# A change to a kernel

A Trainium2 kernel in raw Bass. Each change is traced through the code before it is run; then its result is given, and at the end why.

## The inputs

The reference program's inputs, by name, type and shape:

~~~text
x: float32 [6250, 64]
src: int32 [206250]
dst: int32 [206250]
edge_attr_32: float32 [206250, 32]
L0_gnn_W1: float32 [160, 64]
L0_gnn_b1: float32 [64]
L0_gnn_W2: float32 [64, 64]
L0_gnn_b2: float32 [64]
L0_gnn_Wa1: float32 [160, 64]
L0_gnn_ba1: float32 [64]
L0_gnn_Wa2: float32 [64, 1]
L0_gnn_ba2: float32 [1]
L0_gnn_Wu1: float32 [128, 64]
L0_gnn_bu1: float32 [64]
L0_gnn_Wu2: float32 [64, 64]
L0_gnn_bu2: float32 [64]
~~~

## The kernel

This version passes the check below. Parts that the changes do not touch are left out, as marked.

~~~python
import concourse.bass as bass
from concourse import mybir
# ... lines 3 to 16 stand in the diff
    H2 = 2 * U
    U1 = U + 1
    TG = EDGE_TILES
    GE = TG * P
    NG = -(-C // GE)
    LAST = NG - 1
    TQ = 4
# ... lines 24 to 30 stand in the diff
    NBT = 4
    NB = NT // NBT
    NPAIR = (NT + 1) // 2
    UT = 8
    UB = NT // UT
    RING = 6
# ... lines 37 to 43 stand in the diff
    p_tab = nc.dram_tensor("p_tab", (N, H2), F32).ap()
    q_tab = nc.dram_tensor("q_tab", (N, H2), F32).ap()
    ctx = ExitStack()
    with ctx:
        def sb(name, shape, dt=F32):
            return ctx.enter_context(nc.sbuf_tensor(name, shape, dt))
        def sem(name):
            return ctx.enter_context(nc.semaphore(name))
        def flat(t):
            return t[:].rearrange("p a b -> p (a b)")
        ident = sb("ident", [P, P])
        iota = sb("iota", [P, P])
        row_no = sb("row_no", [P, 1])
        ones = sb("ones", [P, P])
        tile0 = sb("tile0", [P, NT])
        mask = sb("mask", [P, TL])
# ... lines 60 to 65 stand in the diff
        wu1d = sb("wu1d", [P, P])
        wu1a = sb("wu1a", [U, U])
        wu2d = sb("wu2d", [P, P])
        bu1c = sb("bu1c", [P, 1])
        bu2b = sb("bu2b", [P, D])
# ... lines 71 to 82 stand in the diff
        wsum = sb("wsum", [P, 2])
        zp = sb("zp", [P, 1])
# ... lines 85 to 87 left out
        bad1 = sb("bad1", [1, 4])
        flag = sb("flag", [1, 1], I32)
# ... lines 90 to 102 stand in the diff
        lgb = sb("lgb", [P, 4 * TG])
# ... lines 104 to 113 left out
        zall = sb("zall", [P, 1])
# ... lines 115 to 142 stand in the diff
        (base_ok, baseB_done, baseB_ok, var_ok, hn_ok, hT_done, h_ok, p_done, p_act, p_dve, q_done, q_ok) = (
            sem(n) for n in ("base_ok", "baseB_done", "baseB_ok", "var_ok", "hn_ok", "hT_done", "h_ok",
                             "p_done", "p_act", "p_dve", "q_done", "q_ok"))
        row_st = [sem(f"row_st{i}") for i in range(RING)]
        ef_ld = [sem("ef_ld0"), sem("ef_ld1")]
        src_ld = [sem("src_ld0"), sem("src_ld1")]
# ... lines 149 to 155 stand in the diff
        (w_ok, wm_ok, v_ok, part_done, acc_ok, ref_ok) = (
            sem(n) for n in ("w_ok", "wm_ok", "v_ok", "part_done", "acc_ok", "ref_ok"))
        (bad_ok, misfit_ok, flag_ok) = (sem(n) for n in ("bad_ok", "misfit_ok", "flag_ok"))
        (ws_ok, zp_ok, refx_ok, scaled_ok, zall_done, zall_ok, rz_ok) = (
            sem(n) for n in ("ws_ok", "zp_ok", "refx_ok", "scaled_ok", "zall_done", "zall_ok", "rz_ok"))
# ... lines 161 to 170 left out
        def wait(eng, s, n):
            if not (isinstance(n, int) and n <= 0):
                eng.wait_ge(s, n)
# ... lines 174 to 180 left out
        def rows_of(b):
            return P if b < UB else U
# ... lines 183 to 191 left out
        def is_last(g):
            return isinstance(g, int) and g == LAST
        def following(g):
# ... lines 195 to 215 stand in the diff
        out_t = out[0:(NT - 1) * P, :].rearrange("(t p) d -> p t d", p=P)
# ... lines 217 to 219 left out
        def _(sp):
            for h in (0, 2):
                t0, t1 = PIECES[h][0], min(PIECES[h][1], NT - 1)
# ... lines 223 to 238 stand in the diff
            sp.dma_start(w2e[U:U1, :], b2[None, :]).then_inc(w_ld2, 16)
            for j in range(2):
                half = slice(j * D, (j + 1) * D)
                sp.dma_start(bu1c[half, :], bu1[:, None]).then_inc(w_ld2, 16)
            sp.dma_start(b_q[:, 0:U], b1[None, :].broadcast_to([P, U])).then_inc(w_ld2, 16)
# ... lines 244 to 250 stand in the diff
                sp.dma_start(wu2d[half, half], Wu2).then_inc(w_ld2, 16)
            def store_rows(tab, tab_t, b, i):
                if b < NB:
                    sp.dma_start(tab_t[:, b * NBT:(b + 1) * NBT, :], rows[:, i % RING, :, :]).then_inc(row_st[i % RING], 16)
                else:
                    sp.dma_start(tab[(NT - 1) * P:N, :], rows[0:LT, i % RING, 0, :]).then_inc(row_st[i % RING], 16)
            for b in range(NB + 1):
# ... lines 258 to 283 stand in the diff
                if b < UB:
                    sp.dma_start(out_t[:, b * UT:(b + 1) * UT, :], y[:, b % 2, :, :]).then_inc(out_st[b % 2], 16)
# ... lines 286 to 290 left out
        def _(pool):
# ... lines 292 to 295 left out
            nc.gpsimd.memset(mask[:], 0.0).then_inc(zeroed, 1)
# ... lines 297 to 302 stand in the diff
            nc.gpsimd.affine_select(out=ident[:], in_=ident[:], compare_op=ALU.not_equal, fill=1.0,
                                    base=0, pattern=[[-1, P]], channel_multiplier=1).then_inc(ident_ok, 1)
            nc.gpsimd.affine_select(out=mask[:], in_=mask[:], compare_op=ALU.is_gt, fill=1.0,
                                    base=DUP, pattern=[[-P, TL]], channel_multiplier=-1).then_inc(const_ok, 1)
            rows_stored(pool, NB + 1)
            def gather(g, a):
                if g < 2:
                    pool.wait_ge(src_ld[g], 16)
                for q in range(tiles(g) // TQ):
                    if g > 1:
                        if q == 3:
                            pool.wait_ge(tile_ok, g - 1)
# ... lines 315 to 321 stand in the diff
            groups(pool, gather)
            pool.wait_ge(flag_ok, 1)
            misfit = pool.value_load(flag[0:1, 0:1], min_val=0, max_val=1)
            with pool.If(misfit == 1):
                nc.gpsimd.iota(tile0[:], [[P, NT]], base=0, channel_multiplier=0,
                               allow_small_or_imprecise_dtypes=True).then_inc(g_step, 1)
                def gather_all(g):
                    pool.wait_ge(g_start, g + 1)
                    pool.dma_start(dst_g[:, 0:tiles(g)], dst[:, bass.ds(g * TG, tiles(g))]).then_inc(g_ld, 16)
                    pool.dma_start(src_i[:, 0:tiles(g)], src[:, bass.ds(g * TG, tiles(g))]).then_inc(g_ld, 16)
                    load_ef(pool, g, 0, g_ld)
                    pool.wait_ge(g_ld, (g + 1) * 48)
                    pool.sem_inc(turn, 1)
                    for t in range(tiles(g)):
                        pool.indirect_dma_start(p_rows[:, 0, t * H2:(t + 1) * H2], None, p_tab,
                                                bass.IndirectOffsetOnAxis(src_i[:, t:t + 1], 0)).then_inc(g_gath, 16)
                        pool.indirect_dma_start(p_rows[:, 1, t * H2:(t + 1) * H2], None, q_tab,
# ... lines 339 to 344 left out
        def _(act):
# ... lines 346 to 377 left out
            for b in range(NB + 1):
# ... lines 379 to 381 left out
                if b == 1:
# ... lines 383 to 407 stand in the diff
                if not (isinstance(g, int) and g == 0):
                    nc.scalar.activation(fade[:, a:a + 1], neg_max[:, bass.ds(g - 1, 1)], ACT.Exp, scale=-1.0, bias=nm).then_inc(w_ok, 1)
# ... lines 410 to 431 stand in the diff
            act.wait_ge(ref_ok, 2 * LAST + 1)
# ... lines 433 to 437 left out
            misfit = act.value_load(flag[0:1, 0:1], min_val=0, max_val=1)
            with act.If(misfit == 1):
# ... lines 440 to 446 stand in the diff
                group_any(0)
                with act.Fori(1, LAST) as g:
# ... lines 449 to 456 left out
        def _(pe):
# ... lines 458 to 466 left out
            def table_rows(b, w, done):
                for t in range(tiles_of(b)):
                    k, half = t // 2, slice(t % 2 * D, (t % 2 + 1) * D)
                    last = nc.tensor.matmul(ps_p[b % 2][t % 2][:, k * H2:(k + 1) * H2], hP[half, (2 * b + k) * P:(2 * b + k + 1) * P], w[half, :],
# ... lines 471 to 473 left out
            for b in range(NB + 1):
# ... lines 475 to 477 left out
                wait(pe, p_act, by_act(b - 2))
                wait(pe, p_dve, by_dve(b - 2))
# ... lines 480 to 486 stand in the diff
                    pe.wait_ge(p_dve, by_dve(NB))
                wait(pe, q_ok, b - 1)
# ... lines 489 to 493 left out
            nc.tensor.matmul(ps_ww[0:U1, 0:U], w2T[:], wu1a[:], start=True, stop=True).then_inc(ww_done, 1)
            pe.wait_ge(ww_ok, 2)
# ... lines 496 to 509 stand in the diff
                pe.wait_ge(hot_ok, 2 * g + 2)
                wait(pe, acc_ok, g)
                T = tiles(g)
# ... lines 513 to 515 left out
                for t in range(T):
                    last = nc.tensor.matmul(ps_part[0:U1, 0:WIN], v[:, t, :], hot[:, t * WIN:(t + 1) * WIN], start=(t == 0), stop=(t == T - 1))
                last.then_inc(part_done, 1)
# ... lines 519 to 546 stand in the diff
                if t in (0, TL // 2):
                    pe.wait_ge(hot_ok, 2 * LAST + 1 + 2 * t // TL)
# ... lines 549 to 551 left out
                last = nc.tensor.matmul(ps_part[0:U1, 0:WIN], v[:, t, :], hot[:, t * WIN:(t + 1) * WIN], start=(t == 0), stop=(t == TL - 1))
            last.then_inc(part_done, 1)
            pe.wait_ge(flag_ok, 1)
            misfit = pe.value_load(flag[0:1, 0:1], min_val=0, max_val=1)
            with pe.If(misfit == 1):
                def group_any(g):
                    pe.wait_ge(g_ld, (g + 1) * 48)
                    T = tiles(g)
# ... lines 560 to 568 stand in the diff
                    pe.wait_ge(g_gmax, g + 1)
                    nc.tensor.matmul(ps_small[:, 0:1], ones[0:1, :], gmax[:], start=True, stop=True).then_inc(g_maxB, 1)
                    pe.wait_ge(g_v, g + 1)
                    def tile_sums(i):
                        pe.wait_ge(g_hot, i + 1)
                        for t in range(T):
                            last = nc.tensor.matmul(ps_part[0:U1, 0:P], v[:, t, :], hot_g[:, t, :], start=(t == 0), stop=(t == T - 1))
# ... lines 576 to 580 left out
                with pe.Fori(1, LAST) as g:
                    group_any(g)
# ... lines 583 to 590 stand in the diff
                n = (units(b) + 1) // 2
                pe.wait_ge(scaled_ok, b + 1)
                for j in range(min(2, units(b))):
                    cols = acc[:, b * UT * P:(b * UT + units(b)) * P].rearrange("p (t n) -> p t n", n=P)[:, j::2, :]
                    last = nc.tensor.matmul(ps_u[b][j * U:(j + 1) * U, 0:n * P].rearrange("p (t n) -> p t n", n=P), wws[:], cols,
                                            start=False, stop=True)
                last.then_inc(u_done, 1)
            def new_rows(b):
                pe.wait_ge(su_ok, b + 1)
                wait(pe, y_ok, b - 1)
                for k in range((units(b) + 1) // 2):
                    n = D * min(2, units(b) - 2 * k)
                    last = nc.tensor.matmul(ps_y[b % 2][:, k * P:k * P + n], su[0:n, b % 2, k * P:(k + 1) * P], wu2d[0:n, 0:n], start=True, stop=True)
                last.then_inc(y_done, 1)
            own_part(5)
            for b in range(UB + 1):
                aggregate(b)
                if b == 1:
                    own_part(6)
# ... lines 610 to 613 left out
        def _(dve):
            steps = [0]
            def chain(ins):
                steps[0] += 1
                ins.then_inc(dve_step, 1)
                dve.wait_ge(dve_step, steps[0])
# ... lines 620 to 662 left out
            normalise(1)
# ... lines 664 to 688 stand in the diff
            chain(nc.vector.tensor_copy(bu2c, bu2b[:]))
            chain(nc.vector.tensor_copy(iota_c, iota[:]))
            dve.wait_ge(ww_done, 2)
            nc.vector.tensor_copy(ww[:], ps_ww[0:U1, 0:U]).then_inc(ww_ok, 1)
            nc.vector.memset(zp[:], 0.0)
# ... lines 694 to 706 stand in the diff
                nc.vector.tensor_scalar(flag[:], bad1[:, 2:3], 0.0, None, ALU.is_gt).then_inc(flag_ok, 1)
            def one_hots(g, k):
                T = tiles(g)
                t0, n = k * (T // 2), T // 2
                nc.vector.tensor_tensor(hot[:, t0 * WIN:(t0 + n) * WIN].rearrange("p (t n) -> p t n", t=n),
                                        iota_c[:, 0:WIN].unsqueeze(1).broadcast_to([P, n, WIN]),
                                        rel[:, bass.ds(g * TG + t0, n)].unsqueeze(2).broadcast_to([P, n, WIN]), ALU.is_equal).then_inc(hot_ok, 1)
# ... lines 714 to 723 stand in the diff
                win = acc[:, bass.ds(node, WIN)]
# ... lines 725 to 735 left out
            def weigh(T, a, ab):
                nc.vector.tensor_reduce(wsum[:, a:a + 1], ps_w[:, 0:T], AX.X, ALU.add)
                return nc.vector.tensor_tensor(v[:, 0:T, :], s2[:, ab, 0:T, 0:U1], ps_w[:, 0:T].unsqueeze(2).broadcast_to([P, T, U1]), ALU.mult)
# ... lines 739 to 749 stand in the diff
                nc.vector.tensor_scalar(lgb[:, 0:T], lg[:, 0:T], ba2c[:], None, ALU.add).then_inc(lg_ok, 1)
# ... lines 751 to 753 left out
            def lane_max(g):
                T = tiles(g)
# ... lines 756 to 775 left out
            def group(g, a):
# ... lines 777 to 794 left out
                if late:
# ... lines 796 to 801 stand in the diff
            def last_group(g, a):
# ... lines 803 to 821 left out
            def total_weight(zall_done, zall_ok, rz_ok, scale_ok):
                dve.wait_ge(zall_done, 1)
                nc.vector.tensor_copy(zall[:], ps_zall).then_inc(zall_ok, 1)
                dve.wait_ge(zall_ok, 1)
# ... lines 826 to 831 stand in the diff
                    worst_fit()
                if g == 2:
                    nc.vector.tensor_tensor(x_sb[:], x_sb[:], bu2c.unsqueeze(1).broadcast_to([P, NT, D]), ALU.add).then_inc(x_ok, 1)
            node_before, node = last_group(LAST, 0)
# ... lines 836 to 842 left out
            set_ref(LAST, node)
            dve.wait_ge(w_ok, 2 * NG)
            nc.vector.tensor_tensor(ps_w[:, 0:TL], ps_w[:, 0:TL], mask[:], ALU.mult).then_inc(wm_ok, 1)
            dve.wait_ge(wm_ok, 1)
            nc.vector.tensor_tensor(v[:, 0:TL, :], s2[:, 0, 0:TL, 0:U1], ps_w[:, 0:TL].unsqueeze(2).broadcast_to([P, TL, U1]), ALU.mult).then_inc(v_ok, 1)
            one_hots(LAST, 1)
            nc.vector.tensor_reduce(wsum[:, 0:1], ps_w[:, 0:TL], AX.X, ALU.add).then_inc(ws_ok, 1)
            dve.wait_ge(ws_ok, 1)
            nc.vector.scalar_tensor_tensor(zp[:], zp[:], fade[:, 0:1], wsum[:, 0:1], ALU.mult, ALU.add).then_inc(zp_ok, 1)
            total_weight(zall_done, zall_ok, rz_ok, scale_ok)
            misfit = dve.value_load(flag[0:1, 0:1], min_val=0, max_val=1)
            with dve.If(misfit == 1):
# ... lines 855 to 859 left out
                def group_any(g):
# ... lines 861 to 863 left out
                    T = tiles(g)
                    def link(ins):
                        k[0] += 1
                        ins.then_inc(g_dve, 1)
                        dve.wait_ge(g_dve, g * per_group + k[0])
# ... lines 869 to 876 stand in the diff
                    nc.vector.tensor_reduce(pmax[:], lgb[:, 0:T], AX.X, ALU.max).then_inc(g_pmax, 1)
# ... lines 878 to 937 left out
_INS = ["x"] + ["L0_gnn_" + n for n in ("W1", "b1", "W2", "b2", "Wa1", "ba1", "Wa2", "ba2", "Wu1", "bu1", "Wu2", "bu2")]
def kernel(**inputs):
# ... lines 940 to 942 left out
    P = 128
    GE = EDGE_TILES * P
    full = N_EDGES // GE * GE
    last = -(-(N_EDGES - full) // (4 * P)) * 4 * P
    edges = np.concatenate([np.arange(full), np.arange(N_EDGES - last, N_EDGES)])
    src, dst, ef = (np.ascontiguousarray(inputs[n])[edges] for n in ("src", "dst", "edge_attr_32"))
# ... lines 949 to 962 stand in the diff
    args.append(nc.dram_tensor("out", inputs["x"].shape, F32, kind="ExternalOutput").ap())
# ... lines 964 to 966 left out
~~~

## The check

Each version is built for the chip and then run in the instruction-level simulator with its race detector on. The run must end, and the outputs must be finite and agree with the reference within bounds. A version can fail by a data race, a semaphore race, a deadlock, NaN or inf, wrong values, a read of memory that it has not written, or a refusal by the build. The simulator fills memory that was never written with NaN and refuses most reads of bytes that still belong to an earlier tile.

## Change 1, to the kernel above

~~~diff
--- before.py
+++ after.py
@@ -3,14 +3,16 @@
 from contextlib import ExitStack
 N_EDGES = 206250
 EDGE_TILES = 20
+TILE = 128
 F32 = mybir.dt.float32
 I32 = mybir.dt.int32
 ALU = mybir.AluOpType
 ACT = mybir.ActivationFunctionType
 AX = mybir.AxisListType
-def build(nc, x, src, dst, dst_row, efT, W1, b1, W2, b2, Wa1, ba1, Wa2, ba2, Wu1, bu1, Wu2, bu2, out):
+def build(nc, x, src, dst, dst_h, ef_h, W1, b1, W2, b2, Wa1, ba1, Wa2, ba2, Wu1, bu1, Wu2, bu2, out):
     N, D = x.shape
-    DE, C = efT.shape
+    C = TILE * src.shape[1]
+    DE = W1.shape[0] - 2 * D
     U = W2.shape[0]
     E = N_EDGES
     P = 128
@@ -24,7 +26,13 @@
     NQ = TG // TQ
     TL = (C - LAST * GE) // P
     DUP = C - E
-    WIN = P - DE
+    WIN = 96
+    QW = DE
+    HB = 2 * QW
+    NQT = C // (TQ * P)
+    QH = TQ // 2 * P
+    GH = NQ * QH
+    SLOTS = 3
     NT = -(-N // P)
     NP = NT * P
     LT = N - (NT - 1) * P
@@ -37,7 +45,7 @@
     ACT_ODD = 6
     assert NT == NB * NBT + 1 and NT == UB * UT + 1 and NG % 2 == 1 and NB == 12
     assert 0 <= DUP < P and TL % TQ == 0 and TL > 2 * TQ and src.shape == (P, C // P)
-    assert H2 == P and 2 * D == P and U == D and DE * TQ == P
+    assert H2 == P and 2 * D == P and U == D and 2 * HB == P and dst_h.shape == (2, C // 2) and ef_h.shape == (HB, C // 2) and NG + NQT <= 512
     PIECES = [(0, 4 * NBT), (4 * NBT, 8 * NBT), (8 * NBT, NT)]
     EPS = 1e-5
     LOW = -3.0e38
@@ -60,6 +68,7 @@
         w_p = sb("w_p", [P, H2])
         w_q = sb("w_q", [P, H2])
         b_q = sb("b_q", [P, H2])
+        row_in = sb("row_in", [P, 2])
         wa2 = sb("wa2", [P, U])
         ba2c = sb("ba2c", [P, 1])
         w2e = sb("w2e", [U1, U])
@@ -71,12 +80,11 @@
         x_sb = sb("x_sb", [P, NT, D])
         hP = sb("hP", [P, NPAIR * P])
         stat = sb("stat", [P, 6, NT])
-        first_i = sb("first_i", [1, NG], I32)
-        first_f = sb("first_f", [1, NG])
-        base_f = sb("base_f", [1, NG])
-        base_i = sb("base_i", [1, NG], I32)
-        base = sb("base", [P, NG])
-        row_of = sb("row_of", [P, NG])
+        first_i = sb("first_i", [1, NQT], I32)
+        first_f = sb("first_f", [1, NQT])
+        bases_f = sb("bases_f", [1, NG + NQT])
+        bases_i = sb("bases_i", [1, NG + NQT], I32)
+        base = sb("base", [P, NG + NQT])
         back = sb("back", [1, NG])
         bad = sb("bad", [P, 3])
         last_neg = sb("last_neg", [P, 1])
@@ -90,13 +98,14 @@
         src_all = sb("src_all", [P, C // P], I32)
         src_i = sb("src_i", [P, TG], I32)
         dst_g = sb("dst_g", [P, TG], I32)
-        dst_b = sb("dst_b", [WIN, TG * P], I32)
+        dst_b = sb("dst_b", [P, GH], I32)
         rel = sb("rel", [P, C // P])
         rel_g = sb("rel_g", [P, 2, TG])
-        q_win = sb("q_win", [P, 2, H2])
+        q_win = sb("q_win", [P, 2, NQ, H2])
         p_rows = sb("p_rows", [P, 2, TG * H2])
         hot = sb("hot", [P, TG * WIN])
-        comb = sb("comb", [P, 2, TG * P])
+        comb = sb("comb", [P, 2, GH])
+        sq = sb("sq", [P, NT, D])
         s2 = sb("s2", [P, 2, TG, 2 * U1])
         prod = sb("prod", [P, 3 * TQ, U])
         lg = sb("lg", [P, TG])
@@ -115,28 +124,30 @@
         rz = sb("rz", [P, 1])
         s2_all = s2[:].rearrange("p a t u -> p (a t u)")
         dst_i = s2_all[:, 0:C // P].bitcast(I32)
+        rel_q = hot[:, 0:C // P]
         rows = s2_all[:, C // P:C // P + RING * NBT * H2].rearrange("p (a t u) -> p a t u", a=RING, t=NBT)
         xc = flat(p_rows)[:, 0:2 * NPAIR * D].rearrange("p (t d) -> p t d", d=D)
-        sq = flat(comb)[:, 0:NT * D].rearrange("p (t d) -> p t d", d=D)
         su = flat(p_rows)[:, 0:2 * UT * D].rearrange("p (a n) -> p a n", a=2)
         y = s2_all[:, 0:2 * UT * D].rearrange("p (a t d) -> p a t d", a=2, t=UT)
         hot_g = s2[:, 1].rearrange("p t u -> p (t u)")[:, 0:TG * P].rearrange("p (t n) -> p t n", t=TG)
-        bank = [ctx.enter_context(nc.psum_tensor(f"bank{i}", [P, 512], F32)) for i in range(8)]
-        ps_z = bank[0:NQ]
+        z = ctx.enter_context(nc.psum_tensor("z", [P, SLOTS, 2, 512], F32))
+        bank = [z[:, i // 2, i % 2, :] for i in range(2 * SLOTS)] + [ctx.enter_context(nc.psum_tensor(f"bank{i}", [P, 512], F32)) for i in (6, 7)]
+        node_no = bank[7][:, 3 * P:3 * P + 2 * NQ].rearrange("p (a q) -> p a q", a=2)
         ps_small = bank[5]
         ps_part = bank[6]
-        ps_w = ps_small[:, 2 * P:2 * P + TG]
+        ps_w = ps_part[:, 2 * P:2 * P + TG]
         iota_c = bank[7][:, 0:P]
         wa2c = bank[7][:, P:P + U]
         bu2c = bank[7][:, 2 * P:2 * P + D]
         ps_hT = bank[0:2]
         ps_p = [[bank[2], bank[3]], [bank[4], bank[6]]]
         ps_ww = bank[5]
-        ps_u = [bank[3], bank[4], bank[0], bank[1], bank[2], bank[5], bank[3]]
+        ps_u = [bank[2], bank[3], bank[4], bank[5], bank[0], bank[1], bank[2]]
         ps_zall = bank[7][:, 2 * P + D:2 * P + D + 1]
         ps_y = [bank[6], bank[7]]
         (zeroed, blank, ident_ok, const_ok, w_ld, w_ld2, first_ld, x_ok, low_ok, dve_step) = (
             sem(n) for n in ("zeroed", "blank", "ident_ok", "const_ok", "w_ld", "w_ld2", "first_ld", "x_ok", "low_ok", "dve_step"))
+        node_ok = sem("node_ok")
         xc_ok, sq_ok, std_ok, ww_done, ww_ok, scale_ok = (
             sem(n) for n in ("xc_ok", "sq_ok", "std_ok", "ww_done", "ww_ok", "scale_ok"))
         x_ld = [sem(f"x_ld{h}") for h in range(len(PIECES))]
@@ -149,7 +160,7 @@
         dst_ld, dst_b_ld = sem("dst_ld"), sem("dst_b_ld")
         win_ld = [sem("win_ld0"), sem("win_ld1")]
         gath = [[sem(f"gath{a}{q}") for q in range(NQ)] for a in range(2)]
-        (row_ok, rel_ok, hot_ok, abs_ok, comb_ok) = (sem(n) for n in ("row_ok", "rel_ok", "hot_ok", "abs_ok", "comb_ok"))
+        (rel_ok, hot_ok, own_ok) = (sem(n) for n in ("rel_ok", "hot_ok", "own_ok"))
         tile_ok = sem("tile_ok")
         (z_done, z_ok, silu_ok, s_ok, lg_ok, qmax_ok, qmaxB_ok, top_ok, negm_ok) = (
             sem(n) for n in ("z_done", "z_ok", "silu_ok", "s_ok", "lg_ok", "qmax_ok", "qmaxB_ok", "top_ok", "negm_ok"))
@@ -195,21 +206,33 @@
             return tuple(g + k if not isinstance(g, int) or g + k <= LAST else None for k in (1, 2))
         def tiles(g):
             return TL if is_last(g) else TG
+        def quarters(g):
+            return tiles(g) // TQ
+        def slot(g, q):
+            return z[:, (g * NQ + q) % SLOTS, :, 0:QH]
+        def windows_landed(g):
+            return 32 * (NQ * (g // 2) + quarters(g))
         def per(a, g, n):
             return (g - a) * (n // 2) + n
         def halves(t):
-            return t.rearrange("p (t h u) -> p t h u", t=TQ, h=2)
+            return t.rearrange("p b (k u) -> p b k u", u=U)
+        def pairs(t):
+            return t.rearrange("p (b k u) -> p b (k u)", b=2, u=H2)
         def silu_rows(a, q):
             return s2[:, a, q * TQ:(q + 1) * TQ, :].rearrange("p t (h u) -> p t h u", h=2)[:, :, :, 0:U]
-        def load_window(eng, g, a):
-            node = eng.value_load(base_i[0:1, bass.ds(g, 1)], min_val=0, max_val=N - WIN)
-            eng.dma_start(q_win[0:WIN, a, :], q_tab[bass.ds(node, WIN), :]).then_inc(win_ld[a], 16)
+        def load_windows(eng, g, a):
+            for q in range(quarters(g)):
+                node = eng.value_load(bases_i[0:1, bass.ds(NG + g * NQ + q, 1)], min_val=0, max_val=N - QW)
+                for h in range(2):
+                    eng.dma_start(q_win[h * HB:h * HB + QW, a, q, :], q_tab[bass.ds(node, QW), :]).then_inc(win_ld[a], 16)
         def load_ef(eng, g, a, s):
-            T = tiles(g)
-            eng.dma_start(comb[WIN:P, a, 0:T * P], efT[:, bass.ds(g * GE, T * P)]).then_inc(s, 16)
+            n = quarters(g) * QH
+            for h in range(2):
+                eng.dma_start(comb[h * HB + QW:(h + 1) * HB, a, 0:n], ef_h[h * QW:(h + 1) * QW, bass.ds(g * GH, n)]).then_inc(s, 16)
         def load_dst_b(eng, g):
-            T = tiles(g)
-            eng.dma_start(dst_b[:, 0:T * P], dst_row[:, bass.ds(g * GE, T * P)].broadcast_to([WIN, T * P])).then_inc(dst_b_ld, 16)
+            n = quarters(g) * QH
+            for h in range(2):
+                eng.dma_start(dst_b[h * HB:h * HB + QW, 0:n], dst_h[h:h + 1, bass.ds(g * GH, n)].broadcast_to([QW, n])).then_inc(dst_b_ld, 16)
         x_t = x[0:(NT - 1) * P, :].rearrange("(t p) d -> p t d", p=P)
         p_t = p_tab[0:(NT - 1) * P, :].rearrange("(t p) d -> p t d", p=P)
         q_t = q_tab[0:(NT - 1) * P, :].rearrange("(t p) d -> p t d", p=P)
@@ -223,16 +246,15 @@
                 sp.dma_start(x_sb[:, t0:t1, :], x_t[:, t0:t1, :]).then_inc(x_ld[h], 16)
             sp.wait_ge(zeroed, 1)
             sp.dma_start(x_sb[0:LT, NT - 1, :], x[(NT - 1) * P:N, :]).then_inc(x_ld[2], 16)
-            with nc.allow_non_contiguous_dma(reason="one dst of each group"):
-                sp.dma_start(first_i[:, 0:LAST], dst_row[:, 0:LAST * GE].rearrange("a (g e) -> a g e", e=GE)[:, :, 0]).then_inc(first_ld, 16)
-            sp.dma_start(first_i[:, LAST:NG], dst_row[:, LAST * GE:LAST * GE + 1]).then_inc(first_ld, 16)
+            with nc.allow_non_contiguous_dma(reason="one dst of each quarter"):
+                sp.dma_start(first_i[:], dst_h[0:1, :].rearrange("a (q e) -> a q e", e=QH)[:, :, 0]).then_inc(first_ld, 16)
             sp.dma_start(src_all[:, 0:TG], src[:, 0:TG]).then_inc(src_ld[0], 16)
             sp.dma_start(src_all[:, TG:C // P], src[:, TG:C // P]).then_inc(src_ld[1], 16)
             sp.dma_start(dst_i, dst).then_inc(dst_ld, 16)
-            load_dst_b(sp, 0)
-            for a in range(2):
-                sp.dma_start(q_win[WIN:P, a, 0:U], W1[2 * D:2 * D + DE, :]).then_inc(w_ld2, 16)
-                sp.dma_start(q_win[WIN:P, a, U:H2], Wa1[2 * D:2 * D + DE, :]).then_inc(w_ld2, 16)
+            for h in range(2):
+                w_rows = q_win[h * HB + QW:(h + 1) * HB].rearrange("p a q u -> p (a q) u")
+                sp.dma_start(w_rows[:, :, 0:U], W1[2 * D:2 * D + DE, :].unsqueeze(1).broadcast_to([DE, 2 * NQ, U])).then_inc(w_ld2, 16)
+                sp.dma_start(w_rows[:, :, U:H2], Wa1[2 * D:2 * D + DE, :].unsqueeze(1).broadcast_to([DE, 2 * NQ, U])).then_inc(w_ld2, 16)
             sp.dma_start(wa2[:], Wa2.rearrange("a b -> b a").broadcast_to([P, U])).then_inc(w_ld2, 16)
             sp.dma_start(ba2c[:], ba2[None, :].broadcast_to([P, 1])).then_inc(w_ld2, 16)
             sp.dma_start(w2e[0:U, :], W2).then_inc(w_ld2, 16)
@@ -244,7 +266,8 @@
             sp.dma_start(b_q[:, U:H2], ba1[None, :].broadcast_to([P, U])).then_inc(w_ld2, 16)
             sp.dma_start(bu2b[:], bu2[None, :].broadcast_to([P, D])).then_inc(w_ld2, 16)
             sp.dma_start(wu1a[:], Wu1[D:D + U, :]).then_inc(w_ld2, 16)
-            sp.wait_ge(blank, 3)
+            sp.wait_ge(blank, 4)
+            load_dst_b(sp, 0)
             for j in range(2):
                 half = slice(j * D, (j + 1) * D)
                 sp.dma_start(wu1d[half, half], Wu1[0:D, :]).then_inc(w_ld2, 16)
@@ -258,26 +281,28 @@
                 sp.wait_ge(p_act, by_act(b))
                 wait(sp, p_dve, by_dve(b))
                 store_rows(p_tab, p_t, b, b)
-            sp.wait_ge(var_ok, 3)
-            load_ef(sp, 0, 0, ef_ld[0])
-            load_ef(sp, 1, 1, ef_ld[1])
             for b in range(NB + 1):
                 sp.wait_ge(q_ok, b + 1)
                 store_rows(q_tab, q_t, b, NB + 1 + b)
             sp.wait_ge(base_ok, 1)
             rows_stored(sp, 2 * (NB + 1))
-            load_window(sp, 0, 0)
-            load_window(sp, 1, 1)
-            sp.wait_ge(abs_ok, 2)
+            load_windows(sp, 0, 0)
+            sp.wait_ge(own_ok, 1)
             load_dst_b(sp, 1)
+            load_ef(sp, 0, 0, ef_ld[0])
+            load_windows(sp, 1, 1)
+            sp.wait_ge(own_ok, 2)
+            load_dst_b(sp, 2)
+            load_ef(sp, 1, 1, ef_ld[1])
             def load_group(g, a):
                 nxt2 = following(g)[1]
                 if nxt2 is not None:
-                    sp.wait_ge(abs_ok, 2 * g + 4)
-                    load_dst_b(sp, nxt2)
                     sp.wait_ge(z_done, (g + 1) * NQ)
+                    load_windows(sp, nxt2, a)
+                    sp.wait_ge(own_ok, g + 3)
+                    if nxt2 < LAST:
+                        load_dst_b(sp, nxt2 + 1)
                     load_ef(sp, nxt2, a, ef_ld[a])
-                    load_window(sp, nxt2, a)
             groups(sp, load_group)
             for b in range(UB + 1):
                 sp.wait_ge(y_ok, b + 1)
@@ -297,6 +322,7 @@
             nc.gpsimd.memset(xc[:, NT, :], 0.0).then_inc(blank, 1)
             nc.gpsimd.memset(wu1d[:], 0.0).then_inc(blank, 1)
             nc.gpsimd.memset(wu2d[:], 0.0).then_inc(blank, 1)
+            nc.gpsimd.memset(dst_b[:], 0).then_inc(blank, 1)
             nc.gpsimd.iota(iota[:], [[1, P]], base=0, channel_multiplier=0, allow_small_or_imprecise_dtypes=True).then_inc(const_ok, 1)
             nc.gpsimd.iota(row_no[:], [[0, 1]], base=0, channel_multiplier=-1, allow_small_or_imprecise_dtypes=True).then_inc(const_ok, 1)
             pool.wait_ge(zeroed, 3)
@@ -315,7 +341,7 @@
                         else:
                             pool.wait_ge(z_ok, (g - 2) * NQ + q + 1)
                     for t in range(q * TQ, (q + 1) * TQ):
-                        if g > 1 and t == 3 * TQ + 1:
+                        if g > 1 and t == 3 * TQ + 2:
                             pool.wait_ge(z_ok, (g - 2) * NQ + q + 1)
                         pool.indirect_dma_start(p_rows[:, a, t * H2:(t + 1) * H2], None, p_tab,
                                                 bass.IndirectOffsetOnAxis(src_all[:, g * TG + t:g * TG + t + 1], 0)).then_inc(gath[a][q], 16)
@@ -383,25 +409,10 @@
                     square(2)
                 if b == 3:
                     root(3, *PIECES[2])
-            HALF = [(0, 2 * TQ * P), (2 * TQ * P, TG * P)]
-            def one_hot_abs(g, a, k):
-                c0, c1 = HALF[k][0], min(HALF[k][1], tiles(g) * P)
-                if k == 0:
-                    act.wait_ge(dst_b_ld, 16 * (g + 1))
-                    wait(act, z_done, (g - 1) * NQ)
-                nc.scalar.activation(comb[0:WIN, a, c0:c1], dst_b[:, c0:c1], ACT.Abs, bias=row_of[0:WIN, bass.ds(g, 1)]).then_inc(abs_ok, 1)
-            def one_hot_relu(g, a, k):
-                c0, c1 = HALF[k][0], min(HALF[k][1], tiles(g) * P)
-                act.wait_ge(abs_ok, 2 * g + k + 1)
-                nc.scalar.activation(comb[0:WIN, a, c0:c1], comb[0:WIN, a, c0:c1], ACT.Relu, scale=-1.0, bias=ones[0:WIN, 0:1]).then_inc(comb_ok, 1)
-            act.wait_ge(row_ok, 1)
-            for g in range(2):
-                for k in range(2):
-                    one_hot_abs(g, g, k)
-                    one_hot_relu(g, g, k)
             nc.scalar.activation(ref[:], ones[0:U1, 0:1].broadcast_to([U1, NP]), ACT.Copy, scale=LOW).then_inc(low_ok, 1)
             def weights(g, a):
                 act.wait_ge(negm_ok, 4 * (g + 1))
+                wait(act, part_done, g)
                 nm = neg_max[:, bass.ds(g, 1)]
                 act.sem_inc(turn, 1)
                 nc.scalar.activation(ps_w[:, 0:tiles(g)], lgb[:, 0:tiles(g)], ACT.Exp, bias=nm).then_inc(w_ok, 1)
@@ -410,22 +421,13 @@
                 else:
                     nc.scalar.activation(fade[:, a:a + 1], row_no[:], ACT.Exp).then_inc(w_ok, 1)
             def group(g, a):
-                nxt2 = following(g)[1]
                 if is_last(g):
                     weights(g - 1, 1 - a)
-                for q in range(tiles(g) // TQ):
+                for q in range(quarters(g)):
                     act.wait_ge(z_ok, g * NQ + q + 1)
-                    nc.scalar.activation(silu_rows(a, q), halves(ps_z[q][:]), ACT.Silu).then_inc(silu_ok, 1)
-                    if q == 2:
-                        if g > 0 and not is_last(g):
-                            weights(g - 1, 1 - a)
-                        if nxt2 is not None:
-                            one_hot_abs(nxt2, a, 0)
-                    if q == 3 and nxt2 is not None:
-                        one_hot_relu(nxt2, a, 0)
-                    if q == 4 and nxt2 is not None:
-                        one_hot_abs(nxt2, a, 1)
-                        one_hot_relu(nxt2, a, 1)
+                    nc.scalar.activation(silu_rows(a, q), halves(slot(g, q)), ACT.Silu).then_inc(silu_ok, 1)
+                    if q == 2 and g > 0 and not is_last(g):
+                        weights(g - 1, 1 - a)
             groups(act, group)
             nc.scalar.activation(rz[:], ones[:, 0:1], ACT.Exp)
             weights(LAST, 0)
@@ -440,7 +442,7 @@
                 def group_any(g):
                     for q in range(tiles(g) // TQ):
                         act.wait_ge(g_zok, g * NQ + q + 1)
-                        nc.scalar.activation(silu_rows(0, q), halves(ps_z[q % 2][:]), ACT.Silu).then_inc(g_th, 1)
+                        nc.scalar.activation(silu_rows(0, q), halves(z[:, q % 2, :, 0:QH]), ACT.Silu).then_inc(g_th, 1)
                     act.wait_ge(g_negm, g + 1)
                     nc.scalar.activation(ps_w[:, 0:tiles(g)], lgb[:, 0:tiles(g)], ACT.Exp, bias=neg_max[:, 1:2]).then_inc(g_w, 1)
                     nc.scalar.activation(fade[:, 0:1], neg_max[:, 0:1], ACT.Exp, scale=-1.0, bias=neg_max[:, 1:2]).then_inc(g_w, 1)
@@ -480,7 +482,7 @@
                 table_rows(b, w_p, p_done)
                 if b == 9:
                     pe.wait_ge(base_ok, 1)
-                    nc.tensor.matmul(ps_small[:, 0:NG], ones[0:1, :], base_f[:], start=True, stop=True).then_inc(baseB_done, 1)
+                    nc.tensor.matmul(ps_small[:, 0:NG + NQT], ones[0:1, :], bases_f[:], start=True, stop=True).then_inc(baseB_done, 1)
             for b in range(NB + 1):
                 if b == 0:
                     pe.wait_ge(p_act, by_act(NB))
@@ -496,14 +498,14 @@
             pe.wait_ge(q_ok, NB + 1)
             def zmm(g, a, q):
                 if q == 0:
-                    pe.wait_ge(ef_ld[a], per(a, g, 16))
-                    pe.wait_ge(win_ld[a], per(a, g, 16))
-                wait(pe, silu_ok, (g - 1) * NQ + q + 1)
-                if q in (0, 2):
-                    pe.wait_ge(comb_ok, 2 * g + 1 + q // 2)
-                for t in range(q * TQ, (q + 1) * TQ):
-                    last = nc.tensor.matmul(ps_z[q][:, (t % TQ) * H2:(t % TQ + 1) * H2], comb[:, a, t * P:(t + 1) * P], q_win[:, a, :],
-                                            start=True, stop=True)
+                    pe.wait_ge(ef_ld[a], per(a, g, 32))
+                    pe.wait_ge(win_ld[a], windows_landed(g))
+                wait(pe, silu_ok, g * NQ + q + 1 - SLOTS)
+                out = slot(g, q)
+                for k in range(TQ // 2):
+                    for h in range(2):
+                        rows_h, cols = slice(h * HB, (h + 1) * HB), slice(q * QH + k * P, q * QH + (k + 1) * P)
+                        last = nc.tensor.matmul(out[:, h, k * H2:(k + 1) * H2], comb[rows_h, a, cols], q_win[rows_h, a, q, :], start=True, stop=True)
                 last.then_inc(z_done, 1)
             def sums(g):
                 pe.wait_ge(v_ok, g + 1)
@@ -519,28 +521,28 @@
             def group(g, a):
                 nxt = following(g)[0]
                 late = not (isinstance(g, int) and g == 0)
-                quarters = range(tiles(nxt) // TQ) if nxt is not None else []
-                for q in [q for q in (0,) if q in quarters]:
+                qs = range(quarters(nxt)) if nxt is not None else []
+                for q in [q for q in (0,) if q in qs]:
                     zmm(nxt, 1 - a, q)
-                for q in [q for q in (1, 2) if q in quarters]:
+                for q in [q for q in (1,) if q in qs]:
                     zmm(nxt, 1 - a, q)
                 if late:
                     sums(g - 1)
-                for q in [q for q in (3, 4) if q in quarters]:
+                for q in [q for q in (2, 3, 4) if q in qs]:
                     zmm(nxt, 1 - a, q)
             def own_part(b):
                 n = (units(b) + 1) // 2 * P
                 wait(pe, su_ok, b - 5)
                 nc.tensor.matmul(ps_u[b][0:rows_of(b), 0:n], wu1d[:, 0:rows_of(b)], hP[:, b * UT // 2 * P:b * UT // 2 * P + n], start=True, stop=False)
-            for q in range(NQ):
+            for q in range(SLOTS):
                 zmm(0, 0, q)
+            zmm(0, 0, 3)
+            zmm(0, 0, 4)
             groups(pe, group)
-            pe.wait_ge(silu_ok, (LAST - 1) * NQ + 5)
-            own_part(0)
-            own_part(1)
-            pe.wait_ge(silu_ok, LAST * NQ + TL // TQ)
-            for b in range(2, 5):
-                own_part(b)
+            for q in range(TL // TQ):
+                pe.wait_ge(silu_ok, LAST * NQ + q + 1)
+                own_part(2 * q)
+                own_part(2 * q + 1)
             pe.wait_ge(acc_ok, LAST)
             pe.wait_ge(v_ok, NG)
             for t in range(TL):
@@ -560,9 +562,11 @@
                     for q in range(T // TQ):
                         wait(pe, g_zok, g * NQ + q - 1)
                         pe.sem_inc(turn, 1)
-                        for t in range(q * TQ, (q + 1) * TQ):
-                            last = nc.tensor.matmul(ps_z[q % 2][:, (t % TQ) * H2:(t % TQ + 1) * H2], comb[WIN:P, 0, t * P:(t + 1) * P], q_win[WIN:P, 0, :],
-                                                    start=True, stop=True)
+                        for k in range(TQ // 2):
+                            for h in range(2):
+                                rows_h, cols = slice(h * HB + QW, (h + 1) * HB), slice(q * QH + k * P, q * QH + (k + 1) * P)
+                                last = nc.tensor.matmul(z[:, q % 2, h, k * H2:(k + 1) * H2], comb[rows_h, 0, cols], q_win[rows_h, 0, 0, :],
+                                                        start=True, stop=True, skip_group_check=True)
                         last.then_inc(g_z, 1)
                     pe.wait_ge(g_pmax, g + 1)
                     nc.tensor.transpose(ps_small[0:1, 0:P], pmax[:], ident[:]).then_inc(g_maxT, 1)
@@ -583,8 +587,8 @@
                 group_any(LAST)
                 pe.wait_ge(g_zp, 1)
                 nc.tensor.matmul(ps_zall, ones[:], zp[:], start=True, stop=True).then_inc(g_zall, 1)
-                own_part(2)
-                own_part(3)
+                for b in range(6):
+                    own_part(b)
                 pe.wait_ge(g_scale, 1)
             pe.wait_ge(scale_ok, 1)
             def aggregate(b):
@@ -664,25 +668,38 @@
             variance(2)
             inverse_root(2, *PIECES[2])
             normalise(2)
-            dve.wait_ge(first_ld, 32)
+            dve.wait_ge(first_ld, 16)
             chain(nc.vector.tensor_copy(first_f[:], first_i[:]))
-            chain(nc.vector.tensor_scalar(base_f[:], first_f[:], float(N - WIN), None, ALU.min))
-            nc.vector.tensor_copy(base_i[:], base_f[:]).then_inc(base_ok, 1)
+            nc.vector.tensor_scalar(bases_f[:, 0:NG], first_f[:, ::NQ], float(N - WIN), None, ALU.min)
+            chain(nc.vector.tensor_scalar(bases_f[:, NG:], first_f[:], float(N - QW), None, ALU.min))
+            nc.vector.tensor_copy(bases_i[:], bases_f[:]).then_inc(base_ok, 1)
             for b in range(ACT_ODD, NB):
                 take_p(b)
             dve.wait_ge(baseB_done, 1)
             dve.wait_ge(const_ok, 4)
-            nc.vector.tensor_scalar(row_of[:], ps_small[:, 0:NG], -1.0, row_no[:], ALU.mult, ALU.add).then_inc(row_ok, 1)
-            nc.vector.tensor_copy(base[:], ps_small[:, 0:NG]).then_inc(baseB_ok, 1)
+            nc.vector.tensor_copy(base[:], ps_small[:, 0:NG + NQT]).then_inc(baseB_ok, 1)
+            chain(nc.vector.tensor_scalar(row_in[:, 0:1], row_no[:], float(-HB), float(HB), ALU.is_le, ALU.mult))
+            chain(nc.vector.tensor_tensor(row_in[:, 1:2], row_no[:], row_in[:, 0:1], ALU.add))
             dve.wait_ge(w_ld2, WS)
             for b in range(NB + 1):
                 take_q(b)
+            dve.wait_ge(baseB_ok, 1)
+            def own_nodes(g, a):
+                n = quarters(g)
+                nc.vector.tensor_scalar(node_no[:, a, 0:n], base[:, NG + g * NQ:NG + g * NQ + n], row_in[:, 1:2], None, ALU.add).then_inc(node_ok, 1)
+                dve.wait_ge(node_ok, g + 1)
+                dve.wait_ge(dst_b_ld, 32 * (g + 1))
+                wait(dve, z_done, (g - 1) * NQ)
+                nc.vector.tensor_tensor(comb[:, a, 0:n * QH].rearrange("p (q e) -> p q e", e=QH), dst_b[:, 0:n * QH].rearrange("p (q e) -> p q e", e=QH),
+                                        node_no[:, a, 0:n].unsqueeze(2).broadcast_to([P, n, QH]), ALU.is_equal).then_inc(own_ok, 1)
+            own_nodes(0, 0)
             dve.wait_ge(dst_ld, 16)
-            dve.wait_ge(baseB_ok, 1)
             CG = LAST * TG
             nc.vector.tensor_tensor(rel[:, 0:CG].rearrange("p (g t) -> p g t", t=TG), dst_i[:, 0:CG].rearrange("p (g t) -> p g t", t=TG),
                                     base[:, 0:LAST].unsqueeze(2).broadcast_to([P, LAST, TG]), ALU.subtract).then_inc(rel_ok, 1)
             nc.vector.tensor_scalar(rel[:, CG:CG + TL], dst_i[:, CG:CG + TL], base[:, LAST:NG], None, ALU.subtract).then_inc(rel_ok, 1)
+            nc.vector.tensor_tensor(rel_q.rearrange("p (q t) -> p q t", t=TQ), dst_i.rearrange("p (q t) -> p q t", t=TQ),
+                                    base[:, NG:].unsqueeze(2).broadcast_to([P, NQT, TQ]), ALU.subtract).then_inc(rel_ok, 1)
             dve.wait_ge(ww_done, 1)
             nc.vector.tensor_copy(w2T[:], ps_ww[0:U, 0:U1]).then_inc(ww_ok, 1)
             chain(nc.vector.tensor_copy(wa2c, wa2[:]))
@@ -694,13 +711,18 @@
             rows_stored(dve, 2 * (NB + 1))
             chain(nc.vector.memset(s2[:, :, :, U:U1], 1.0))
             def worst_fit():
-                dve.wait_ge(rel_ok, 2)
-                chain(nc.vector.tensor_tensor(back[:, 0:LAST], base_f[:, 0:LAST], base_f[:, 1:NG], ALU.subtract))
+                dve.wait_ge(rel_ok, 3)
+                chain(nc.vector.tensor_tensor(back[:, 0:LAST], bases_f[:, 0:LAST], bases_f[:, 1:NG], ALU.subtract))
                 chain(nc.vector.tensor_reduce(bad1[:, 0:1], back[:, 0:LAST], AX.X, ALU.max))
                 chain(nc.vector.tensor_reduce(bad[:, 0:1], rel[:], AX.X, ALU.max))
                 chain(nc.vector.tensor_reduce(bad[:, 1:2], rel[:], AX.X, ALU.min))
                 chain(nc.vector.tensor_scalar(bad[:, 0:1], bad[:, 0:1], float(1 - WIN), None, ALU.add))
-                nc.vector.scalar_tensor_tensor(bad[:, 2:3], bad[:, 1:2], -1.0, bad[:, 0:1], ALU.mult, ALU.max).then_inc(bad_ok, 1)
+                chain(nc.vector.scalar_tensor_tensor(bad[:, 2:3], bad[:, 1:2], -1.0, bad[:, 0:1], ALU.mult, ALU.max))
+                chain(nc.vector.tensor_reduce(bad[:, 0:1], rel_q, AX.X, ALU.max))
+                chain(nc.vector.tensor_reduce(bad[:, 1:2], rel_q, AX.X, ALU.min))
+                chain(nc.vector.tensor_scalar(bad[:, 0:1], bad[:, 0:1], float(1 - QW), None, ALU.add))
+                chain(nc.vector.scalar_tensor_tensor(bad[:, 0:1], bad[:, 1:2], -1.0, bad[:, 0:1], ALU.mult, ALU.max))
+                nc.vector.tensor_tensor(bad[:, 2:3], bad[:, 2:3], bad[:, 0:1], ALU.max).then_inc(bad_ok, 1)
             def set_flag():
                 dve.wait_ge(misfit_ok, 1)
                 chain(nc.vector.tensor_tensor(bad1[:, 2:3], bad1[:, 1:2], bad1[:, 0:1], ALU.max))
@@ -714,10 +736,11 @@
             def set_ref(g, node):
                 nc.vector.tensor_scalar(ref[:, bass.ds(node, WIN)], ones[0:U1, 0:WIN], neg_max[0:U1, bass.ds(g, 1)], -1.0, ALU.mult, ALU.mult).then_inc(ref_ok, 1)
             def base_node(g):
-                return dve.value_load(base_i[0:1, bass.ds(g, 1)], min_val=0, max_val=N - WIN)
+                return dve.value_load(bases_i[0:1, bass.ds(g, 1)], min_val=0, max_val=N - WIN)
             def add_part(g, a, node=None):
                 node = base_node(g) if node is None else node
                 dve.wait_ge(part_done, g + 1)
+                dve.wait_ge(w_ok, 2 * (g + 2))
                 if g == 1:
                     nc.vector.tensor_reduce(bad1[:, 1:2], ps_part[0:1, P:2 * P], AX.X, ALU.max).then_inc(misfit_ok, 1)
                     set_flag()
@@ -739,11 +762,13 @@
             def add_rows(g, a, q):
                 dve.wait_ge(z_done, g * NQ + q + 1)
                 dve.wait_ge(gath[a][q], per(a, g, 16 * TQ))
-                n = 0
+                zq = slot(g, q)
+                got = pairs(p_rows[:, a, q * TQ * H2:(q + 1) * TQ * H2])
                 if q == 3:
-                    n = H2
-                    nc.vector.tensor_tensor(ps_z[q][:, 0:n], ps_z[q][:, 0:n], p_rows[:, a, q * 512:q * 512 + n], ALU.add).then_inc(tile_ok, 1)
-                nc.vector.tensor_tensor(ps_z[q][:, n:], ps_z[q][:, n:], p_rows[:, a, q * 512 + n:(q + 1) * 512], ALU.add).then_inc(z_ok, 1)
+                    nc.vector.tensor_tensor(zq[:, 0, :], zq[:, 0, :], got[:, 0, :], ALU.add).then_inc(tile_ok, 1)
+                    nc.vector.tensor_tensor(zq[:, 1, :], zq[:, 1, :], got[:, 1, :], ALU.add).then_inc(z_ok, 1)
+                else:
+                    nc.vector.tensor_tensor(zq, zq, got, ALU.add).then_inc(z_ok, 1)
             def biased(g):
                 T = tiles(g)
                 dve.wait_ge(s_ok, (g + 1) * 4)
@@ -796,6 +821,8 @@
                     one_hots(g - 1, 0)
                     one_hots(g - 1, 1)
                     weighted(g - 1, 1 - a)
+                if following(g)[1] is not None:
+                    own_nodes(g + 2, a)
                 if g == LAST - 1:
                     add_rows(g, a, 3)
                     add_rows(g, a, 4)
@@ -826,6 +853,7 @@
                 nc.vector.reciprocal(rz[:], zall[:]).then_inc(rz_ok, 1)
                 dve.wait_ge(rz_ok, 1)
                 nc.vector.tensor_scalar(wws[:], ww[:], rz[0:U1, :], None, ALU.mult).then_inc(scale_ok, 1)
+            own_nodes(1, 1)
             for g in range(LAST):
                 group(g, g % 2)
                 if g == 0:
@@ -869,8 +897,10 @@
                     dve.wait_ge(g_gath, g * 32 * TG + 32 * T)
                     for q in range(T // TQ):
                         dve.wait_ge(g_z, g * NQ + q + 1)
-                        link(nc.vector.tensor_tensor(ps_z[q % 2][:], ps_z[q % 2][:], p_rows[:, 0, q * 512:(q + 1) * 512], ALU.add))
-                        nc.vector.tensor_tensor(ps_z[q % 2][:], ps_z[q % 2][:], p_rows[:, 1, q * 512:(q + 1) * 512], ALU.add).then_inc(g_zok, 1)
+                        zq = z[:, q % 2, :, 0:QH]
+                        cols = slice(q * TQ * H2, (q + 1) * TQ * H2)
+                        link(nc.vector.tensor_tensor(zq, zq, pairs(p_rows[:, 0, cols]), ALU.add))
+                        nc.vector.tensor_tensor(zq, zq, pairs(p_rows[:, 1, cols]), ALU.add).then_inc(g_zok, 1)
                         logits(0, q, q + 1, g_th, g * NQ + q + 1, g_silu, (g * NQ + q) * 2)
                     dve.wait_ge(g_silu, (g * NQ + T // TQ) * 2)
                     link(nc.vector.tensor_scalar(lgb[:, 0:T], lg[:, 0:T], ba2c[:], None, ALU.add))
@@ -949,14 +979,14 @@
     laid = {
         "src": src.reshape(-1, P).T,
         "dst": dst.reshape(-1, P).T,
-        "dst_row": dst.reshape(1, -1),
-        "efT": ef.T,
+        "dst_h": dst.reshape(-1, 2, 2 * P).transpose(1, 0, 2).reshape(2, -1),
+        "ef_h": ef.reshape(-1, 2, 2 * P, ef.shape[1]).transpose(1, 3, 0, 2).reshape(2 * ef.shape[1], -1),
     }
     for name in _INS:
         laid[name] = inputs[name]
     nc = bacc.Bacc("TRN2", target_bir_lowering=False, num_devices=1)
     arrays, args = {}, []
-    for name in ["x", "src", "dst", "dst_row", "efT"] + _INS[1:]:
+    for name in ["x", "src", "dst", "dst_h", "ef_h"] + _INS[1:]:
         a = np.ascontiguousarray(laid[name])
         arrays[name] = a
         args.append(nc.dram_tensor(name, a.shape, mybir.dt.from_np(a.dtype), kind="ExternalInput").ap())
~~~

### Trace

1. Hunks, in order.
   - Signature: `dst_h`, `ef_h` replace `dst_row`, `efT`.
   - Constants: WIN 96, QW 32, HB 64, NQT, QH 256, GH 1280, SLOTS 3.
   - SBUF: `row_in`, `bases_f/i`, wider `base`, `dst_b` on 128 partitions, `q_win` per quarter, `comb` folded, `sq` separate, `rel_q` inside `hot`.
   - PSUM: `z` of six banks plus banks 6 and 7; `node_no` in bank 7, `ps_w` moved to bank 6, `ps_u` permuted.
   - Semaphores: `node_ok`, `own_ok` come; `row_ok`, `abs_ok`, `comb_ok` go.
   - SP: per-quarter windows, split ef and dst loads, new waits.
   - Pool: memset of `dst_b`, moved `z_ok` wait.
   - ACT: Abs/Relu one-hot removed, `part_done` wait added.
   - PE: `zmm` by half rows, three slots, reordered quarters and own parts.
   - DVE: bases, `row_in`, `own_nodes`, `rel_q`, extra fit tests, `add_part` wait, reshaped `add_rows`.
   - Host: folded layouts.

2. Numbers. 206250 edges: 80 full groups of 2560 make 204800; the other 1450 round up to 1536. C = 206336, NG = 81, LAST = 80, TL = 12, DUP = 86, NQT = 403. NG + NQT = 484, inside the asserted 512 and one bank of fp32. `z` takes 3·2·2 KiB = six banks and two more make eight, all of PSUM. DE is 32 by the old assert `DE * TQ == P`.

3. Layout. Host `dst.reshape(-1, 2, 2 * P)` splits each 512-edge quarter in two halves of 256; `dst_h[h]` holds half h, and `ef_h` rows h·32.. hold its features. In `zmm` the column slice q·256 + k·128 with half h is tile 2h + k, and output goes to `out[:, h, k*H2:...]`. `pairs` splits four gathered rows as (b, k), b = h, so tile 2b + k matches. `halves` yields `b (k u)` to `b k u`; read by column as `p b (k u)` with u = 64, order is b, then tile-half. The 4-D view sits beside `silu_rows` [p, t, h, u]; its letters are [p, b, 2k, u], so dims are 2×4×64 against 4×2×64, equal in element count and in streaming order. Whether the builder compares dims there is not something the Trainium skill says; streaming order gives the right placement.

4. Windows. `load_windows` issues 10 DMAs for a full group, 160 counts; `windows_landed(0)` = 32·5 = 160, g = 2 gives 320, g = 80 gives 32·(200 + 3) = 6496, equal to what was issued on slot 0. Each wait is for the total, so partial counts cannot satisfy it early. `per(a, g, 32)` gives 32, then 64: two ef DMAs a group. Both agree.

5. `comb` sharing. `own_nodes` writes all 128 partitions, ef rows included. Does ef get overwritten? SP waits `own_ok` g + 3 before `load_ef(sp, nxt2, ...)`, that is, after own_nodes(g + 2). DVE itself waits `z_done` (g + 1)·5 before rewriting the slot. Unused `dst_b` rows are set by the Pool memset, and SP waits `blank` 4 before its first load. Ordered.

6. What does the one-hot now compare? The intended entry is 1 on row r when dst = base + r, because `q_win` row h·64 + r holds q_tab row base + r. The printed iota is
   `nc.gpsimd.iota(row_no[:], [[0, 1]], base=0, channel_multiplier=-1, ...)`,
   so `row_no` on partition p is −p. The removed code used it so: `row_of` = −base − p, then |dst + row_of| = |dst − base − p|, right for that sign.
   New: `row_in[:, 0:1]` = (row_no ≤ −64)·64, that is 0 for p < 64 and 64 for p ≥ 64. `row_in[:, 1:2]` = row_no + that: −p in the low half, −(p − 64) in the high half, so −r.
   Then `nc.vector.tensor_scalar(node_no[:, a, 0:n], base[...], row_in[:, 1:2], None, ALU.add)` gives base − r.
   Partition 0: base; partition 1: base − 1; partition 5: base − 5; partition 69: base − 5.

7. Consequence by hand. Take a quarter with base 100. An edge with dst 100 matches r = 0 and gets q row 100: right. An edge with dst 103 needs base − r = 103, r = −3: no row matches, and its `comb` column is all zero on the 32 one-hot rows. Its z then holds P row plus ef term but no Q row. In an ordinary quarter dst does not fall below base, so only edges of its first node get Q. N lies between 48·128 and 49·128 (NT = 49), about 33 edges a node, so 512 edges cover about 15 nodes; most lose the Q term and `b_q`. Everything stays finite.

8. Could the fallback hide it? `worst_fit` tests rel and `rel_q`, which are dst minus base, and never reads `node_no`. With about 15 nodes a quarter against 32 and about 77 a group against 96, the flag should stay 0 for evenly spread edges, so the wrong z goes into Silu, the logits and the sums.

9. `rel_q` aliasing `hot`: `worst_fit` appears before `g == 2`, and `one_hots(g - 1, ...)` first runs for g = 1. The exact trip sits in a left-out line, but the `rel_ok` 3 wait covers the write.

10. PSUM moves. ACT writes `ps_w` in bank 6 after `part_done` g, so sums(g − 1) is over; DVE's `add_part(g)` waits `w_ok` 2(g + 2), so weights(g + 1) is over. Would an add_part(80) wait for 164 of 162? The final calls are in left-out lines; add_part(79) needs 162 = 2·NG, which exists. No printed line calls add_part(80), so nothing is concluded there.

11. Slots. zmm(g, q) waits `silu_ok` g·5 + q − 2, the tile three before it in the same slot. Startup q = 3 waits 1, which add_rows(0, 0) and Silu supply. At the end, group 80's quarters use slots 1, 2, 0, and `ps_u` begins with banks 2, 3, then 4, 5, then 0, 1, each freed by the quarter just waited for. Halves h write different banks, so the PSUM skill page's ban on two row tiles in one bank is kept.

12. Weighing. The sign in `node_no` is certain on every schedule and depends only on printed lines; the possible wait excess in step 10 rests on unseen ones. The run should end with finite outputs computed mostly without the destination's Q row, well off the reference.

Verdict before the run: it gives wrong values (chance of passing: 4 in 100).

### Result

The version failed with a data race.

~~~text
PsumBankConflict: PSUM bank conflict (core 0): PE WRITE(bank6) and the earlier DVE READ(bank6) both use PSUM bank 6, partitions 0-31, and nothing orders them: the earlier instruction is DVE instruction #2518 and engine PE is only synchronized with DVE instructions through #2516.
Prior Instruction I-24418 : DVE TensorReduce out=[dt.float32@wsum_set:[[2, 128], [1, 1]]] in=[dt.float32@bank6_set+256:[[512, 128], [1, 12]]] op=AluOpType.add axis=AxisListType.X  update:S[ws_ok]++1
Current Instruction I-18022 :  PE Matmult wait:S[hot_ok]>=161 out=[dt.float32@bank6_set:[[512, 65], [1, 96]]] in=[dt.float32@hot_set:[[1920, 128], [1, 96]], dt.float32@v_set:[[1300, 128], [1, 65]]] start_tensor_calc=True stop_tensor_calc=False tile_size=(128, 128) tile_position=(0, 0) 
~~~

## Trying a fix

PE's first final matmul, held to `hot_ok` 161 and `v_ok` NG, writes bank 6. Its latest cover on DVE is #2516, the `v` multiply. Next come `one_hots(LAST, 1)`, #2517, and #2518, the `wsum` reduce, which reads `ps_w` at bank 6 column 256. `ws_ok` follows that read, and PE does not wait for it before the matmul. The change moved `ps_w` from bank 5 into `ps_part`'s bank and left this order. The last bank 6 read must precede the `v_ok` signal: reducing before the multiply, as `weigh` does, needs no new count. The message does not concern step 6's sign error, but that is also real: `row_in` holds -r, so `node_no` must subtract it to give base + r. That line is mended too.

~~~diff
--- before.py
+++ after.py
@@ -687,5 +687,5 @@
             def own_nodes(g, a):
                 n = quarters(g)
-                nc.vector.tensor_scalar(node_no[:, a, 0:n], base[:, NG + g * NQ:NG + g * NQ + n], row_in[:, 1:2], None, ALU.add).then_inc(node_ok, 1)
+                nc.vector.tensor_scalar(node_no[:, a, 0:n], base[:, NG + g * NQ:NG + g * NQ + n], row_in[:, 1:2], None, ALU.subtract).then_inc(node_ok, 1)
                 dve.wait_ge(node_ok, g + 1)
                 dve.wait_ge(dst_b_ld, 32 * (g + 1))
@@ -873,7 +873,7 @@
             nc.vector.tensor_tensor(ps_w[:, 0:TL], ps_w[:, 0:TL], mask[:], ALU.mult).then_inc(wm_ok, 1)
             dve.wait_ge(wm_ok, 1)
+            nc.vector.tensor_reduce(wsum[:, 0:1], ps_w[:, 0:TL], AX.X, ALU.add).then_inc(ws_ok, 1)
             nc.vector.tensor_tensor(v[:, 0:TL, :], s2[:, 0, 0:TL, 0:U1], ps_w[:, 0:TL].unsqueeze(2).broadcast_to([P, TL, U1]), ALU.mult).then_inc(v_ok, 1)
             one_hots(LAST, 1)
-            nc.vector.tensor_reduce(wsum[:, 0:1], ps_w[:, 0:TL], AX.X, ALU.add).then_inc(ws_ok, 1)
             dve.wait_ge(ws_ok, 1)
             nc.vector.scalar_tensor_tensor(zp[:], zp[:], fade[:, 0:1], wsum[:, 0:1], ALU.mult, ALU.add).then_inc(zp_ok, 1)
~~~

The reduce now precedes the multiply whose `v_ok` PE awaits, so both bank 6 reads are ordered before the final matmuls. `ws_ok` and `v_ok` keep their counts, and `wsum` is still awaited before `zp`. Subtraction makes the one-hot rows match base + r. No space or wait is added. The remaining risk is a later fault in the closing phase, where PSUM banks were permuted and some lines are left out. Chance of passing: 77 in 100.

The patched version stopped with an error in the simulator.

~~~text
RuntimeError: I-18265: start=True matmul into z clears the has_written bits of its PSUM bank on partitions 0-127 while an accumulation group is still open there (no stop=True yet): that group's next start=False matmul would overwrite its partial sums instead of accumulating
~~~

### A second try, on top of the first

The run shows the bank 6 race gone; it had hidden this second fault. I-18265 is a `start=True` matmul into `z` over partitions 0-127 with a group still open there. The change put `own_part(2 * q)` and `own_part(2 * q + 1)` in a loop over TL // TQ = 3, so parts 0 to 5 open with `stop=False` before the final sums. The old line `own_part(5)` after them stayed. UB is 6, so part 5 covers 128 rows; its bank, `ps_u[5]`, is bank 1, now inside `z`. The late call starts that group again before `aggregate(5)` closes it. It would only write the same product anew, so deleting it is the repair. The rerun of all six parts after a misfit is likely not the culprit, as that branch is likely not taken, and is left alone.

~~~diff
--- before.py
+++ after.py
@@ -607,5 +607,4 @@
                     last = nc.tensor.matmul(ps_y[b % 2][:, k * P:k * P + n], su[0:n, b % 2, k * P:(k + 1) * P], wu2d[0:n, 0:n], start=True, stop=True)
                 last.then_inc(y_done, 1)
-            own_part(5)
             for b in range(UB + 1):
                 aggregate(b)
~~~

Each of parts 0 to 5 is now opened once on the ordinary path and closed by its own `aggregate`. Part 6 reuses bank 2 after `aggregate(0)` has closed it and after `su_ok`. No semaphore count changes, since `own_part` increments none. What remains is a fault still hidden in the closing phase or in the values, and the chance that the named matmul belongs to the misfit branch. Chance of passing: 77 in 100.

The patched version passed the check.

The pass bears out that deleting the late `own_part(5)` meets the second message; the patched version was not run on a chip. The deletion gives up only a repeated matmul. The first try's "must precede the `v_ok` signal" is too strict: a wait of PE for `ws_ok` before the final matmuls would order the pair too. No run tested the sign hunk alone. The misfit branch's `for b in range(6):` still starts parts 0 to 5 anew, likely refused if taken. That restart cannot simply be deleted, since `group_any` writes banks 0 to 3 and bank 5, which hold most of those parts. Calling that branch "likely not taken" rests on edge data that is not printed.

## Why change 1 failed

The rule that decides the race is that of the Trainium skill's PSUM page: two engines must be kept apart by bank × quadrant, disjoint columns included. In the passing kernel `ps_w` lay in `ps_small`, bank 5, so the late reduce could not meet PE's writes to `ps_part`. VectorE is strict FIFO per the same page, so a `v_ok` raised after the reduce covers it.

On a chip an overlap of the two (not run) raises `PSUM_COLLISION`, and the reads mostly return wrong data. From t = 6 the matmuls wait for `hot_ok` 162, the one-hot just before the reduce, so overlap is likely.

The second fault falls under that page's rule on accumulation groups: a starting matmul clears the written bits of its whole bank in the quadrants it writes. Here the group that it restarted was part 5 itself, with the same operands and before `aggregate(5)`, so by that rule the sum would have come out the same. Before the change `own_part(5)` was opened only at that late line.

The trace in hindsight. Step 10 is incomplete, though the pairs that it names are ordered. It saw "ACT writes `ps_w` in bank 6" and checked that write and `add_part`, but listed no DVE reader of `ps_w`. Comparing the last group's tail with `weigh`, where the reduce stands before the product, would have shown the uncovered read.

Step 11 followed `ps_u` through banks 2 to 5, 0 and 1 and checked that each was free, but did not count the calls: three passes of the new loop already reach part 5, and the unchanged `own_part(5)` comes after them.

Step 12 ranked wrong values first; the unordered pair stopped the run before outputs were compared.

Step 9 is wrong that the trip of `worst_fit` is left out: the last DVE hunk but one ends with `if g == 0:`, and `worst_fit()` is the next printed line. Its conclusion stands.

The sign fault of steps 6 and 7 stands by arithmetic: `row_in[:, 1:2]` is −r, so `ALU.add` gives base − r. The patched version uses `ALU.subtract`. The effect of the wrong sign on the values was not run.

To carry over. When a PSUM tensor moves into a bank and quadrants that another engine uses, list every read and write of it, the epilogue included, and check that each is ordered, before or after, against that engine's accesses. Where the access comes first, a wait of the other engine that counts it or a later compute instruction of the same engine orders the pair. When a loop takes over calls that open accumulation groups, count its passes and look for a call left behind.
